# A change to a kernel

A Trainium2 kernel in Tile for eight cores. Each change is traced through the code before it is run; then its result is given, and at the end why.

## The inputs

From the reference program:

~~~python
kernel_name = 'mk_seq_postln_d1_jaxref_r8_450cb3'
_drawn_inputs = setup_float32
def setup_float32(seed: int=0):
    np.random.seed(seed)
    _w = jnp.asarray
    def _L0_attn_setup():
        import jax, jax.numpy as jnp
        import numpy as np
        import math
        EMBED_DIM = 128
        NUM_HEADS = 16
        HEAD_DIM = EMBED_DIM // NUM_HEADS
        key = jax.random.key(0)
        ks = jax.random.split(key, 5)
        B, S, D = (2, 256, EMBED_DIM)
        s = 1.0 / math.sqrt(D)
        x = jax.random.normal(ks[0], (B, S, D), dtype=jnp.float32)
        W_qkv = jax.random.normal(ks[1], (3 * D, D), dtype=jnp.float32) * s
        b_qkv = jax.random.normal(ks[2], (3 * D,), dtype=jnp.float32) * 0.01
        W_out = jax.random.normal(ks[3], (D, D), dtype=jnp.float32) * s
        b_out = jax.random.normal(ks[4], (D,), dtype=jnp.float32) * 0.01
        return {'x': x, 'W_qkv': W_qkv, 'b_qkv': b_qkv, 'W_out': W_out, 'b_out': b_out}
    _L0_attn_in = _L0_attn_setup()
    def _L0_ffn_setup():
        import jax, jax.numpy as jnp
        import numpy as np
        TOP_K = 8
        key = jax.random.key(0)
        ks = jax.random.split(key, 6)
        B, S, D, F, E = (2, 128, 128, 64, 64)
        x = jax.random.normal(ks[0], (B, S, D), dtype=jnp.float32)
        centroids = jax.random.normal(ks[1], (E, D), dtype=jnp.float32) * 0.05
        expert_biases = jnp.zeros((E,), dtype=jnp.float32)
        Ws_up = jax.random.normal(ks[2], (D, F), dtype=jnp.float32) / np.sqrt(D)
        Ws_down = jax.random.normal(ks[3], (F, D), dtype=jnp.float32) / np.sqrt(F)
        W_up = jax.random.normal(ks[4], (E, D, F), dtype=jnp.float32) / np.sqrt(D)
        W_down = jax.random.normal(ks[5], (E, F, D), dtype=jnp.float32) / np.sqrt(F)
        return {'x': x, 'centroids': centroids, 'expert_biases': expert_biases, 'Ws_up': Ws_up, 'Ws_down': Ws_down, 'W_up': W_up, 'W_down': W_down}
    _L0_ffn_in = _L0_ffn_setup()
    _d = {'L0_attn_x': _L0_attn_in['x'], 'L0_attn_W_qkv': _L0_attn_in['W_qkv'], 'L0_attn_b_qkv': _L0_attn_in['b_qkv'], 'L0_attn_W_out': _L0_attn_in['W_out'], 'L0_attn_b_out': _L0_attn_in['b_out'], 'L0_ffn_centroids': _L0_ffn_in['centroids'], 'L0_ffn_expert_biases': _L0_ffn_in['expert_biases'], 'L0_ffn_Ws_up': _L0_ffn_in['Ws_up'], 'L0_ffn_Ws_down': _L0_ffn_in['Ws_down'], 'L0_ffn_W_up': _L0_ffn_in['W_up'], 'L0_ffn_W_down': _L0_ffn_in['W_down']}
    _x0 = _d['L0_attn_x']
    _d['L0_attn_x'] = jax.random.normal(jax.random.fold_in(jax.random.key(0), 1), (4, 1024, 128), dtype=_x0.dtype)
    del _x0
    return _d
def setup_float32(seed=0):
    import zlib
    import numpy as np
    out = dict(_drawn_inputs(seed))
    spreads = {'L0_ffn_expert_biases': (0.0, 0.1)}
    factors = {}
    for name, (base, spread) in spreads.items():
        noise = np.random.default_rng([zlib.crc32(name.encode()), seed]).standard_normal(out[name].shape)
        drawn = base * np.exp(spread * noise) if base else spread * noise
        out[name] = jnp.asarray(drawn.astype(out[name].dtype))
    for name, factor in factors.items():
        out[name] = (out[name] * factor).astype(out[name].dtype)
    return out
def setup_inputs():
    return {k: jnp.asarray(v).astype(jnp.bfloat16) for k, v in setup_float32(0).items()}
~~~

## The kernel

This version passes the check below. Parts that the changes do not touch are left out, as marked.

~~~python
from collections import deque
from itertools import chain
import numpy as np
import ml_dtypes
import concourse.bass as bass
import concourse.tile as tile
from concourse import mybir
from concourse.masks import make_identity
BF = mybir.dt.bfloat16
F32 = mybir.dt.float32
ACTF = mybir.ActivationFunctionType
ALU = mybir.AluOpType
AX = mybir.AxisListType
ET = mybir.EngineType
S = 1024
H = 16
E = 64
NQ = 512
GROUPS = [(0, 256), (256, 128), (384, 128)]
NA = 384
MOE_ORDER = {ET.Activation}
DIST = [1e9] * H
KD = 12
KF = 25
DIAG_SHIFT = 48.0
RT8 = float(np.sqrt(8.0))
SAFE = 20.0
def input_shard_spec():
    return {"L0_attn_x": (("core_a", "core_b"), None, None)}
def _bf(a):
    return np.asarray(a, dtype=np.float32).astype(ml_dtypes.bfloat16)
def _tables():
    slopes = 2.0 ** (-0.5 * np.arange(H))
    ct = np.zeros((128, 3, 4), np.float32)
    tabs = np.zeros((128, S + NQ + 64), np.float32)
    u = np.arange(S)
    halves = (((u // 128) * 128).astype(np.float32), (u % 128).astype(np.float32))
    k = np.arange(128)
    d = np.abs(k[:, None] - k[None, :])
    mask = np.zeros((128, H, 128), np.float32)
    for h in range(H):
        t, g = divmod(h, 4)
        b = 32 * g
        v = slopes[h] * np.sqrt(8.0)
        shift = float(_bf(v * DIAG_SHIFT))
        mask[:, h, :] = np.exp(shift / np.sqrt(8.0) - slopes[h] * d)
        pieces = []
        for _ in range(3):
            p = float(_bf(v))
            pieces.append(p)
            v -= p
        ct[b + 8:b + 11, 0, t] = 1.0
        tabs[b:b + 8, S + NQ + 16 * t + h] = 1.0
        ct[b + 11, 0, t] = shift
        ct[b + 24, 0, t] = shift
        for w, sg in ((1, 1.0), (2, -1.0)):
            ct[b + 11, w, t] = -1.0
            ct[b + 24, w, t] = 1.0
        for i, p in enumerate(pieces):
            for j in range(2):
                ct[b + 18 + 2 * i + j, 0, t] = p
                tabs[b + 12 + 2 * i + j, :S] = halves[j]
                tabs[b + 18 + 2 * i + j, S:S + NQ] = -halves[j][:NQ]
                for w, sg in ((1, 1.0), (2, -1.0)):
                    ct[b + 12 + 2 * i + j, w, t] = sg * p
    pt = np.zeros((8, 128, 256), np.float32)
    for core in range(8):
        if core % 2 == 0:
            pt[core, :, :128] = np.eye(128)
        else:
            pt[core, :, 128:] = np.eye(128)[:, ::-1]
    return ct, _bf(tabs), _bf(mask), _bf(pt)
def _segments(q0, q1, hp):
    segs = []
    dist = max(DIST[hp], DIST[hp + 1])
    for kb in range(8):
        a = max(q0, int(max(-1e6, 128 * kb - dist)))
        b = min(q1, int(min(1e6, 128 * kb + 128 + dist)))
        if a >= b:
            continue
        cuts = sorted({a, b} | {x for x in (128 * kb, 128 * kb + 128) if a < x < b})
        for p, q in zip(cuts, cuts[1:]):
            kind = "m" if q <= 128 * kb else ("p" if p >= 128 * kb + 128 else "d")
            segs.append((kb, p, q, kind))
    return segs
def _units(segs, width=512):
    units, cur, used = [], [], 0
    for kb, a, b, kind in segs:
        while a < b:
            n = min(width - used, b - a)
            if n > 0:
                cur.append((kb, a, a + n, kind, used))
                used += n
                a += n
            if used == width:
                units.append((cur, used))
                cur, used = [], 0
    if cur:
        units.append((cur, used))
    return units
def kernel(tc, ins, outs):
# ... lines 102 to 112 left out
    cw_d = [nc.dram_tensor(f"cw_scratch{g}", [2, 32, n], BF) for g, (_, n) in enumerate(GROUPS[:-1])]
    with (
        tc.sbuf_pool(name="const", bufs=1) as cst,
        tc.sbuf_pool(name="work", bufs=2) as wk,
        tc.psum_pool(name="psS", bufs=3) as psS,
        tc.psum_pool(name="psO", bufs=1) as psO,
        tc.psum_pool(name="psM", bufs=1) as psM,
    ):
        def st(shape, dt, name):
            return cst.tile(shape, dt, name=name)
        xs = st([128, 8, 128], BF, "xs")
        pt = st([128, 256], BF, "pt")
        wq = st([128, 3, 128], BF, "wq")
        idb = st([128, 128], BF, "idb")
        ctab = st([128, 3, 4], F32, "ctab")
        tabs = st([128, S + NQ + 64], BF, "tabs")
        bcol = st([128, 2], BF, "bcol")
        idpad = st([128, 4, 128], BF, "idpad")
        mask = st([128, H, 128], BF, "mask")
        wo = st([128, 128], BF, "wo")
        bvc = st([128, 1], BF, "bvc")
# ... lines 134 to 160 left out
        nc.sync.dma_start(out=wd[:], in_=ins["L0_ffn_W_down"].rearrange("(i two) f d -> (two f) i d", two=2))
        wpad = st([128, 2, 4, 128], BF, "wpad")
        nc.vector.memset(wpad[:], 0.0)
        nc.vector.memset(idpad[:], 0.0)
        nc.vector.tensor_copy(
            idpad[:].rearrange("p t (g m) -> p (t g) m", m=32)[:, :, 0:8], idb[:].rearrange("p (h m) -> p h m", m=8)
        )
        vaug = st([128, 8, H, 32], BF, "vaug")
        nc.gpsimd.memset(vaug[:, 0:4], 1.0)
        nc.gpsimd.memset(vaug[:, 4:8], 1.0)
        nhalf = st([128, 4], F32, "nhalf")
        nc.gpsimd.memset(nhalf[:], -0.5)
        onev = st([16, 1], BF, "onev")
        nc.gpsimd.memset(onev[:], 1.0)
        flag = st([1, 1], mybir.dt.int32, "flag")
        sqq = st([128, 4, NQ], BF, "sqq")
        sqk = st([128, 4, S], BF, "sqk")
        warm = st([1, 8], F32, "warm")
        nc.vector.memset(warm[:], 0.0)
        idf = st([128, 128], F32, "idf")
        pf = st([128, 128], F32, "pf")
        cvec = st([128, 3, 4], F32, "cvec")
        xT = st([128, S], BF, "xT")
        qT = st([128, 2, 4, NQ], BF, "qT")
        kT = st([128, 4, S], BF, "kT")
        wvo = st([128, 2, 128], BF, "wvo")
        x1 = st([128, 4, 128], F32, "x1")
        x1T = st([128, NQ], F32, "x1T")
        x1b = st([128, NQ], BF, "x1b")
        cwT = st([64, NQ], BF, "cwT")
        res = st([128, 4, 128], BF, "res")
        sel = st([64, E, 64], BF, "sel")
        cenT = st([128, 64], F32, "cenT")
        biasb = st([128, 128], F32, "biasb")
        cwb = [st([128, 32, n], BF, f"cwb{g}") for g, (_, n) in enumerate(GROUPS[:-1])]
        at = [st([128, n // 128, H, 8], BF, f"at{g}") for g, (_, n) in enumerate(GROUPS)]
        osb = [st([128, 4, n], F32, f"osb{g}") for g, (_, n) in enumerate(GROUPS)]
        def s_tile(name):
            return psS.tile([128, 2, 512], F32, name=name, tag="S")
        sus = []
        for g, (c0, n) in enumerate(GROUPS):
            for t in range(4):
                ua = _units(_segments(c0, c0 + n, 4 * t))
                ub = _units(_segments(c0, c0 + n, 4 * t + 2))
                m = max(len(ua), len(ub))
                for i in range(m):
                    sus.append((g, t, [u[i] if i < len(u) else None for u in (ua, ub)], i == 0, i == m - 1))
        first = {}
        lastu = {}
        for i, (g, t, us, _, _) in enumerate(sus):
            for hh in range(2):
                if us[hh] is not None:
                    lastu[(g, t, hh)] = i
        def scores(i):
            g, t, us, _, _ = sus[i]
            tiles = []
            work = [[], []]
            for hh in range(2):
                if us[hh] is None:
                    tiles.append(None)
                    continue
                sp = s_tile("sp")
                tiles.append(sp)
                for kb, a, b, kind, off in us[hh][0]:
                    for e in range(2):
                        work[hh].append((sp[:, e, off:off + b - a], 32 * (2 * hh + e), kb, a, b, kind))
            for j in range(0, max(len(w) for w in work), 2):
                for hh in range(2):
                    for o, r0, kb, a, b, kind in work[hh][j:j + 2]:
                        kk = KD if kind == "d" else KF
                        nc.tensor.matmul(
                            o, lhsT=kT[r0:r0 + kk, t, kb * 128:(kb + 1) * 128],
                            rhs=qT[r0:r0 + kk, 1 if kind == "m" else 0, t, a:b],
                            start=True, stop=True,
                        )
            return tiles
        def exps(i, tiles):
            g, t, us, _, _ = sus[i]
            ps = []
            for hh in range(2):
                if us[hh] is None:
                    ps.append(None)
                    continue
                unit, used = us[hh]
                p = wk.tile([128, 2, 512], BF, name="p", tag="p", bufs=8)
                nc.scalar.activation(p[:, :, 0:used], tiles[hh][:, :, 0:used], ACTF.Exp, scale=float(1.0 / RT8))
                ps.append(p)
            return ps
        def masks(i, ps):
            g, t, us, _, _ = sus[i]
            for hh in range(2):
                if us[hh] is None:
                    continue
                hp = 4 * t + 2 * hh
                p = ps[hh]
                for kb, a, b, kind, off in us[hh][0]:
                    if kind == "d":
                        m0 = a - 128 * kb
                        nc.vector.tensor_mul(
                            p[:, :, off:off + b - a], p[:, :, off:off + b - a], mask[:, hp:hp + 2, m0:m0 + b - a]
                        )
        def exact_attention():
            dist = wk.tile([128, 128], F32, name="dist", tag="dist", bufs=1)
            nc.sync.dma_start(out=dist[:], in_=dist_d[:, :])
            for t in range(4):
                lm = wk.tile([128, 4, 128], F32, name="lm", tag="lm", bufs=1)
                for gi in range(4):
                    slope = 2.0 ** (-0.5 * (4 * t + gi))
                    shift = float(_bf(slope * np.sqrt(8.0) * DIAG_SHIFT)) / RT8
                    nc.vector.tensor_scalar(lm[:, gi, :], dist[:], -slope, shift, op0=ALU.mult, op1=ALU.add)
                for jj in range(4):
                    o = psO.tile([128, 4, 32], F32, name="xo", tag="O")
                    for gi in range(4):
                        r0 = 32 * gi
                        sp = s_tile("xs")
                        for kb in range(8):
                            kk = KD if kb == jj else KF
                            nc.tensor.matmul(
                                sp[:, kb // 4, (kb % 4) * 128:(kb % 4 + 1) * 128],
                                lhsT=qT[r0:r0 + kk, 1 if kb > jj else 0, t, jj * 128:(jj + 1) * 128],
                                rhs=kT[r0:r0 + kk, t, kb * 128:(kb + 1) * 128], start=True, stop=True,
                            )
                        sb = wk.tile([128, 8, 128], F32, name="xsb", tag="xsb", bufs=1)
                        nc.vector.tensor_scalar(
                            sb[:].rearrange("p k n -> p (k n)"), sp[:].rearrange("p a n -> p (a n)"), 1.0 / RT8, None, op0=ALU.mult
                        )
                        nc.vector.tensor_add(sb[:, jj, :], sb[:, jj, :], lm[:, gi, :])
                        mx = wk.tile([128, 1], F32, name="xmx", tag="xmx")
                        nc.vector.tensor_reduce(mx[:], sb[:].rearrange("p k n -> p (k n)"), axis=AX.X, op=ALU.max, negate=True)
                        p = wk.tile([128, 2, 512], BF, name="p", tag="p", bufs=8)
                        pk = p[:].rearrange("p a (k n) -> p (a k) n", n=128)
                        nc.scalar.activation(pk, sb[:], ACTF.Exp, bias=mx[:])
                        tp = psS.tile([128, 8, 128], BF, name="xtp", tag="S")
                        for kb in range(8):
                            nc.tensor.transpose(tp[:, kb, :], pk[:, kb, :], idb[:])
                        p2 = wk.tile([128, 2, 512], BF, name="p", tag="p", bufs=8)
                        p2k = p2[:].rearrange("p a (k n) -> p (a k) n", n=128)
                        nc.vector.tensor_copy(p2k, tp[:])
                        for kb in range(8):
                            nc.tensor.matmul(
                                o[:, gi, :], lhsT=p2k[:, kb, :], rhs=vaug[:, kb, 4 * t + gi, :], start=kb == 0, stop=kb == 7
                            )
                    oc = wk.tile([128, 128], F32, name="xoc", tag="xoc", bufs=1)
                    nc.vector.tensor_copy(oc[:], o[:].rearrange("p h m -> p (h m)"))
                    ot = psM.tile([128, 128], F32, name="xot", tag="M")
                    nc.tensor.transpose(ot[:], oc[:], idf[:])
                    for g, (c0, n) in enumerate(GROUPS):
                        if c0 <= jj * 128 < c0 + n:
                            nc.vector.tensor_copy(osb[g][:, t, jj * 128 - c0:jj * 128 - c0 + 128], ot[:])
            norm_t(0, 0, 2)
            for g in range(len(GROUPS) - 1):
                for _ in fill_post(g):
                    pass
        oacc = {}
        def pvs(i, ps):
            g, t, us, fst, lst = sus[i]
            c0, n = GROUPS[g]
            if fst:
                oacc[0] = psO.tile([128, n], F32, name="o", tag="O")
            o = oacc[0]
            work = [[], []]
            for hh in range(2):
                if us[hh] is None:
                    continue
                merged = []
                for kb, a, b, kind, off in us[hh][0]:
                    if merged and merged[-1][0] == kb and merged[-1][2] == a:
                        merged[-1][2] = b
                    else:
                        merged.append([kb, a, b, off])
                for mi, (kb, a, b, off) in enumerate(merged):
                    last = lastu[(g, t, hh)] == i and mi == len(merged) - 1
                    for e in range(2):
                        work[hh].append((kb, a, b, off, 2 * hh + e, e, last))
            for j in range(0, max(len(w) for w in work), 2):
                for hh in range(2):
                    for kb, a, b, off, gi, e, last in work[hh][j:j + 2]:
                        key = (g, t, gi)
                        nc.tensor.matmul(
                            o[32 * gi:32 * gi + 32, a - c0:b - c0],
                            lhsT=vaug[:, kb, 4 * t + gi, :], rhs=ps[hh][:, e, off:off + b - a],
                            start=key not in first, stop=last, skip_group_check=True,
                            tile_position=(0, 32 * gi),
                        )
                        first[key] = True
            if lst:
                nc.vector.tensor_copy(osb[g][:, t, :], o[:])
        with tc.manual_schedule(engines={ET.PE, ET.Activation, ET.DVE}):
            nc.scalar.activation(warm[:], warm[:], ACTF.Exp)
            wT = psM.tile([128, 3, 128], BF, name="wT", tag="M")
# ... lines 351 to 359 left out
            for half in range(2):
                xp = s_tile("xp")[:, 0, :]
                xps.append(xp)
                for j in range(4):
                    b = half * 4 + j
                    o = xp[:, j * 128:(j + 1) * 128]
                    nc.tensor.matmul(o, lhsT=xs[:, b, :], rhs=pt[:, 0:128], start=True, stop=False)
                    nc.tensor.matmul(o, lhsT=xs[:, 7 - b, :], rhs=pt[:, 128:256], start=False, stop=True)
                if half == 0:
                    nc.vector.tensor_copy(xT[:, 0:256], xps[0][:, 0:256])
                    nc.vector.tensor_copy(xT[:, 256:512], xps[0][:, 256:512])
                    bp = psO.tile([128, 4, 2], F32, name="bp", tag="O")
                    for t in range(4):
                        nc.tensor.matmul(bp[:, t, :], lhsT=idpad[:, t, :], rhs=bcol[:], start=True, stop=True)
                    for w, a in ((0, 1), (1, 0), (2, 0)):
                        nc.vector.tensor_add(cvec[:, w, :], ctab[:, w, :], bp[:, :, a])
                    k0 = s_tile("k0")
                    for c in (0, 256):
                        nc.tensor.matmul(k0[:, 0, c:c + 256], lhsT=wpad[:, 1, 0, :], rhs=xT[:, c:c + 256], start=True, stop=True)
                        nc.tensor.matmul(k0[:, 1, c:c + 256], lhsT=wpad[:, 0, 0, :], rhs=xT[:, c:c + 256], start=True, stop=True)
            nc.scalar.copy(xT[:, 512:1024], xps[1])
            def evac_k(t, ps, c0, a, b):
                nc.vector.scalar_tensor_tensor(
                    kT[:, t, c0 + a:c0 + b], ps[:, a:b], cvec[:, 0, t:t + 1], tabs[:, c0 + a:c0 + b], op0=ALU.add, op1=ALU.add
                )
            def proj_k(t, c0, ps):
                nc.tensor.matmul(ps, lhsT=wpad[:, 1, t, :], rhs=xT[:, c0:c0 + 512], start=True, stop=True)
                evac_k(t, ps, c0, 0, 512)
            def evac_q(t, ps, w, a, b):
                nc.vector.scalar_tensor_tensor(
                    qT[:, w, t, a:b], ps[:, a:b], cvec[:, 1 + w, t:t + 1], tabs[:, S + a:S + b],
                    op0=ALU.add, op1=ALU.add if w == 0 else ALU.subtract,
                )
            def proj_v(half, ps):
                for j in range(4):
                    kb = half * 4 + j
                    nc.tensor.matmul(
                        ps[:, j * 128:(j + 1) * 128], lhsT=xT[:, kb * 128:(kb + 1) * 128], rhs=wvo[:, 0, :], start=True, stop=True
                    )
                nc.vector.tensor_copy(
                    vaug[:, half * 4:half * 4 + 4, :, 0:8], ps.rearrange("p (b h m) -> p b h m", b=4, m=8)
                )
            q0 = k0[:, 1, :]
            evac_k(0, k0[:, 0, :], 0, 0, 256)
            for w in range(2):
                evac_q(0, q0, w, 0, 256)
            tiles = scores(0)
            evac_k(0, k0[:, 0, :], 0, 256, 512)
            m1 = psM.tile([128, 512], F32, name="m1", tag="M")
            proj_v(0, m1[:])
            for w in range(2):
                evac_q(0, q0, w, 256, 512)
            def fill_setup():
                ps = psM.tile([128, 512], F32, name="f", tag="M")
                proj_k(0, 512, ps[:])
                nc.vector.tensor_copy(idf[:], idb[:])
                yield
                ps = psM.tile([128, 512], F32, name="f", tag="M")
                proj_v(1, ps[:])
                yield
                for t in range(1, 4):
                    ps = psM.tile([128, 512], F32, name="f", tag="M")
                    proj_k(t, 0, ps[:])
                    yield
                    ps = psM.tile([128, 512], F32, name="f", tag="M")
                    nc.tensor.matmul(ps[:], lhsT=wpad[:, 0, t, :], rhs=xT[:, 0:512], start=True, stop=True)
                    for w in range(2):
                        evac_q(t, ps[:], w, 0, 512)
                    yield
                    ps = psM.tile([128, 512], F32, name="f", tag="M")
                    proj_k(t, 512, ps[:])
                    yield
                for t in range(4):
                    nc.gpsimd.tensor_mul(sqq[:, t, :], qT[:, 0, t, :], qT[:, 0, t, :])
                    nc.gpsimd.tensor_mul(sqk[:, t, :], kT[:, t, :], kT[:, t, :])
                nc.vector.tensor_add(pf[:], pt[:, 0:128], pt[:, 128:256])
                nc.gpsimd.tensor_copy(sel[:], idb[0:64, 0:64].unsqueeze(2).broadcast_to([64, E, 64]))
                ps = psM.tile([128, 128], BF, name="f", tag="M")
                nc.tensor.transpose(ps[:], wo[:], idb[:])
                nc.vector.tensor_copy(wvo[:, 1, :], ps[:])
                bvr = wk.tile([128, 128], BF, name="bvr", tag="bvr")
                nc.vector.tensor_copy(bvr[:], bvc[:].broadcast_to([128, 128]))
                yield
                ps = psM.tile([128, 128], F32, name="f", tag="M")
                nc.tensor.matmul(ps[:], lhsT=bvr[:], rhs=wvo[:, 1, :], start=True, stop=True)
                nc.vector.tensor_add(biasb[:], ps[:], boutb[:])
                yield
                ps = psM.tile([128, 64], BF, name="f", tag="M")
                nc.tensor.transpose(ps[:], cen[:], idb[0:64, 0:64])
                nc.vector.tensor_copy(cenT[:], ps[:])
                yield
                norm_t(0, 0, 2)
                yield
                yield from guard()
            def guard():
                onesb = tabs[:, S + NQ:].rearrange("p (t h) -> p t h", t=4)
                top = wk.tile([16, 4], F32, name="gtop", tag="gtop")
                for i, sq in enumerate((sqq, sqk[:, :, 0:512], sqk[:, :, 512:1024])):
                    ps = psM.tile([16, 512], F32, name="f", tag="M")
                    for t in range(4):
                        nc.tensor.matmul(ps[:], lhsT=onesb[:, t, :], rhs=sq[:, t, :], start=t == 0, stop=t == 3)
                    nc.vector.tensor_reduce(top[:, i:i + 1], ps[:], axis=AX.X, op=ALU.max)
                    yield
                nc.vector.tensor_max(top[:, 1:2], top[:, 1:2], top[:, 2:3])
                nc.vector.tensor_mul(top[:, 3:4], top[:, 0:1], top[:, 1:2])
                ok = wk.tile([16, 1], BF, name="ok", tag="ok")
                nc.vector.tensor_scalar(ok[:], top[:, 3:4], 8.0 * SAFE * SAFE, None, op0=ALU.is_le)
                ps = psM.tile([1, 1], F32, name="f", tag="M")
                nc.tensor.matmul(ps[:], lhsT=ok[:], rhs=onev[:], start=True, stop=True)
                nc.vector.tensor_copy(flag[:], ps[:])
                yield
            def norm_t(g, ta, tb):
                nt = GROUPS[g][1] // 128
                m = tb - ta
                ot = psM.tile([128, nt, m, 128], F32, name="ot", tag="M")
                for t in range(ta, tb):
                    for j in range(nt):
                        nc.tensor.transpose(ot[:, j, t - ta, :], osb[g][:, t, j * 128:(j + 1) * 128], idf[:])
                ov = ot[:].rearrange("p j t (g m) -> p j (t g) m", m=32)
                rden = wk.tile([128, nt, 4 * m, 1], F32, name="rden", tag="rden")
                nc.vector.reciprocal(rden[:], ov[:, :, :, 8:9])
                nc.vector.tensor_mul(
                    at[g][:, :, 4 * ta:4 * tb, :], ov[:, :, :, 0:8], rden[:].broadcast_to([128, nt, 4 * m, 8])
                )
            def fill_post(g):
                c0, n = GROUPS[g]
                nt = n // 128
                j0 = c0 // 128
                norm_t(g, 0 if nt == 1 else 2, 4)
                yield 1
                aT = psM.tile([128, nt, 128], BF, name="aT", tag="M")
                for j in range(nt):
                    nc.tensor.transpose(aT[:, j, :], at[g][:, j].rearrange("p h m -> p (h m)"), idb[:])
                attT = wk.tile([128, nt, 128], BF, name="attT", tag="attT")
                nc.vector.tensor_copy(attT[:], aT[:])
                yield
                z = psM.tile([128, nt, 128], F32, name="z", tag="M")
                for j in range(nt):
                    jj = j0 + j
                    nc.tensor.matmul(z[:, j, :], lhsT=pt[:, 0:128], rhs=xs[:, jj, :], start=True, stop=False)
                    nc.tensor.matmul(z[:, j, :], lhsT=pt[:, 128:256], rhs=xs[:, 7 - jj, :], start=False, stop=False)
                    nc.tensor.matmul(z[:, j, :], lhsT=attT[:, j, :], rhs=wvo[:, 1, :], start=False, stop=True)
                zsb = wk.tile([128, nt, 128], F32, name="zsb", tag="zsb")
                nc.vector.tensor_add(zsb[:], z[:], biasb[:].unsqueeze(1).broadcast_to([128, nt, 128]))
                stats = wk.tile([128, nt, 6], F32, name="stats", tag="stats")
                mv = wk.tile([128, nt, 2], F32, name="mv", tag="mv")
# ... lines 506 to 514 left out
                xt = psM.tile([128, nt, 128], F32, name="xt", tag="M")
# ... lines 516 to 520 left out
                af = psM.tile([128, nt, E], F32, name="af", tag="M")
# ... lines 522 to 525 left out
                bi = wk.tile([128, nt, E], F32, name="bi", tag="bi")
                nc.vector.tensor_add(bi[:], af[:], ebias[:].unsqueeze(1).broadcast_to([128, nt, E]))
                top = wk.tile([128, nt, 8], F32, name="top", tag="top")
                rep = wk.tile([128, nt, E], F32, name="rep", tag="rep")
# ... lines 530 to 534 left out
                msk = wk.tile([128, nt, E], F32, name="msk", tag="msk")
                nc.vector.tensor_tensor(msk[:], rep[:], bi[:], op=ALU.not_equal)
                yield
                sg = wk.tile([128, nt, E], F32, name="sg", tag="sg")
                nc.scalar.activation(sg[:], af[:], ACTF.Tanh, scale=0.5)
                w2 = wk.tile([128, nt, E], F32, name="w2", tag="w2")
                nc.vector.tensor_scalar(sg[:], sg[:], 0.5, 0.5, op0=ALU.mult, op1=ALU.add)
                nc.vector.tensor_mul(w2[:], sg[:], msk[:])
                sm = wk.tile([128, nt, 1], F32, name="sm", tag="sm")
                nc.vector.tensor_reduce(sm[:], w2[:], axis=AX.X, op=ALU.add)
                nc.vector.tensor_scalar(sm[:], sm[:], 1e-8, None, op0=ALU.add)
                nc.vector.reciprocal(sm[:], sm[:])
                cw = wk.tile([128, nt, E], BF, name="cw", tag="cw")
                nc.vector.tensor_mul(cw[:], w2[:], sm[:].broadcast_to([128, nt, E]))
                yield 2
                cT = psM.tile([64, nt, 128], BF, name="cT", tag="M")
                for j in range(nt):
                    nc.tensor.transpose(cT[:, j, :], cw[:, j, :], idb[:])
                nc.vector.tensor_copy(cwT[:, c0:c0 + n], cT[:].rearrange("p j q -> p (j q)"))
                if g < len(GROUPS) - 1:
                    nc.sync.dma_start(out=cw_d[g][:, :, :].rearrange("two i n -> i two n"), in_=cwT[:, c0:c0 + n])
                    for e2 in range(2):
                        nc.sync.dma_start(
                            out=cwb[g][64 * e2:64 * e2 + 64].rearrange("p i n -> p (i n)"),
                            in_=cw_d[g][e2].rearrange("i n -> (i n)").unsqueeze(0).partition_broadcast(64),
                        )
                yield
            def rstd_of(mv, nt):
                vpe = wk.tile([128, nt], F32, name="vpe", tag="vpe")
                nc.vector.tensor_scalar(vpe[:], mv[:, :, 1], 1e-5, None, op0=ALU.add)
                rstd = wk.tile([128, nt], F32, name="rstd", tag="rstd")
                nc.gpsimd.tensor_tensor(rstd[:], vpe[:], nhalf[:, 0:nt], op=ALU.pow)
                return rstd
            fill = fill_setup()
            pend = deque()
            def retire():
                i, ps = pend.popleft()
                pvs(i, ps)
                if i + 1 == len(sus) or sus[i + 1][0] != sus[i][0]:
                    return fill_post(sus[i][0])
                return iter(())
            more = None
            for i in range(len(sus)):
                ps = exps(i, tiles)
                if len(pend) == 2:
                    fill = chain(fill, retire())
                more = next(fill, None) if more != 2 else 1
                if i + 1 < len(sus):
                    tiles = scores(i + 1)
                if more == 1:
                    more = next(fill, None)
                masks(i, ps)
                pend.append((i, ps))
            last = [retire() for _ in range(len(pend))][-1]
            for _ in fill:
                pass
            fill = last
        safe = nc.values_load(flag[:], min_val=0, max_val=16)
        with tc.If(safe < 16):
            exact_attention()
        with tc.manual_schedule(engines=MOE_ORDER):
            def norm_out(dn, j0, nt):
                stats = wk.tile([128, nt, 6], F32, name="stats2", tag="stats2")
                mv = wk.tile([128, nt, 2], F32, name="mv2", tag="mv2")
                for j in range(nt):
                    nc.vector.bn_stats(stats[:, j, :], dn[:, j, :])
                    nc.vector.bn_aggr(mv[:, j, :], stats[:, j, :])
                rstd = rstd_of(mv, nt)
                yield
                for j in range(nt):
                    nc.vector.tensor_scalar(
                        res[:, j0 + j, :], dn[:, j, :], mv[:, j, 0:1], rstd[:, j:j + 1], op0=ALU.subtract, op1=ALU.mult
                    )
            lastg = len(GROUPS) - 1
            mu = [(0, u) for u in range(8)] + [(1, 0), (1, 1)] + [(2, u) for u in range(4)] + [(1, 2), (1, 3)]
            dn_a = psO.tile([128, NA], F32, name="dna", tag="O")
            dn_b = {}
            def shared(g0, c0, n):
                sh = s_tile("sh")[0:64, 0, 0:n]
                nc.tensor.matmul(sh, lhsT=wsu[:], rhs=x1b[:, c0:c0 + n], start=True, stop=True)
                shs = wk.tile([64, n], BF, name=f"shs{g0}", tag=f"shs{g0}", bufs=1)
                nc.scalar.activation(shs[:], sh, ACTF.Silu)
                return shs
            def up(k):
# ... lines 619 to 628 left out
                hs = wk.tile([128, npu, n], BF, name="hs", tag="hs", bufs=5)
                nc.scalar.activation(hs[:], uv, ACTF.Silu)
                return hs
            def gate(k, hs):
# ... lines 633 to 635 left out
                gs = wk.tile([128, npu, n], BF, name="gs", tag="gs", bufs=4)
# ... lines 637 to 664 left out
            def fill_out(g):
                c0, n = GROUPS[g]
                ds = wk.tile([128, n], F32, name="dsa", tag="dsa", bufs=2)
                nc.vector.tensor_add(ds[:], dn_a[:, c0:c0 + n], x1T[:, c0:c0 + n])
                yield
                dt = s_tile("dta")[:, 0, 0:n].rearrange("p (j d) -> p j d", d=128)
                for j in range(n // 128):
                    nc.tensor.transpose(dt[:, j, :], ds[:, j * 128:(j + 1) * 128], idf[:])
                yield from norm_out(dt, c0 // 128, n // 128)
                send(g)
                yield
            def open_b(shs):
                dn = psM.tile([128, 1, 128], F32, name="dnb", tag="M")
                nc.tensor.matmul(dn[:, 0, :], lhsT=pf[:], rhs=x1[:, NA // 128, :], start=True, stop=False, skip_group_check=True)
                nc.tensor.matmul(dn[:, 0, :], lhsT=shs[:], rhs=wsd[:], start=False, stop=False, skip_group_check=True)
                dn_b[0] = dn
            def moe(fill):
                hold = 0
                def step():
                    nonlocal hold
                    if hold:
                        hold = 0
                    else:
                        with tc.high_priority():
                            hold = next(fill, None) == 2
# ... lines 690 to 697 left out
                def fill_out_b():
                    yield from norm_out(dn_b[0], NA // 128, 1)
                    send(lastg)
                    yield
                def finish():
                    nonlocal outs_
                    k, gs = prev.popleft()
                    down(k, gs)
                    g = mu[k][0]
                    left[g] -= 1
                    if left[g] == 0:
                        outs_ = chain(outs_, fill_out_b() if g == lastg else fill_out(g))
# ... lines 710 to 732 left out
            def send(k):
                ev, (c0, n) = every[k], GROUPS[k]
                cc.remote_dma_broadcast_einops(
                    ev[:], res[:].rearrange("p j d -> p (j d)")[:, c0:c0 + n],
                    remote_sem=cc.sems[k], repeat="R p f -> S p R f",
                )
            def store(cc, k):
                ev, (c0, n) = every[k], GROUPS[k]
                cc.wait_inc(cc.sems[k], 16, acquire=[ev[:]])
                for j in range(n // 128):
                    jj = c0 // 128 + j
                    for hf in range(2):
                        dj = jj if hf == 0 else 3 - jj
                        src = ev[:, :, j * 128:(j + 1) * 128].rearrange("p (b hf) d -> p b hf d", hf=2)
                        (nc.sync if hf == 0 else nc.scalar).dma_start(out=o4[:, :, hf, dj, :], in_=src[:, :, hf, :])
# ... lines 748 to 753 left out
~~~

## The check

Each version is built for the chip and then run in the instruction-level simulator with its race detector on. The run must end, and the outputs must be finite and agree with the reference within bounds. A version can fail by a data race, a semaphore race, a deadlock, NaN or inf, wrong values, a read of memory that it has not written, or a refusal by the build. The simulator fills memory that was never written with NaN and refuses most reads of bytes that still belong to an earlier tile. Tile gives a tile its slot at its first write; tiles of one tag take their slots in the order in which the code first writes them, while other ready work may be reordered; a deadlock over slots is found when the kernel is built. The race detector takes semaphore waits and drains, with what follows from them, as order. Queue order serves between TensorE's matmuls and transposes, except in the row-tile case below; on another engine it does not order a compute instruction's write after an earlier compute instruction's read, whatever the distance. It also counts as data races, when nothing orders them, two engines on one PSUM bank and 32-partition quadrant, reads included; two matmuls from different row tiles of one tiling mode into one bank and quadrant; and two Pool instructions in which different Q7 cores both read or both write the same 16 partitions, the cores being counted from each operand's start partition. A wait on an engine's compute instruction covers its earlier compute instructions. Most reads of SBUF or PSUM bytes last written under another tensor's name are refused, padding included.

## Change 1, to the kernel above

~~~diff
--- before.py
+++ after.py
@@ -19,12 +19,15 @@
 GROUPS = [(0, 256), (256, 128), (384, 128)]
 NA = 384
 MOE_ORDER = {ET.Activation}
-DIST = [1e9] * H
-KD = 12
-KF = 25
-DIAG_SHIFT = 48.0
+KD = 8
+KF = 20
 RT8 = float(np.sqrt(8.0))
-SAFE = 20.0
+SHIFT = 16.0
+SMAX = 66.0
+DEN_LO = float(np.exp(-8.0 - SHIFT))
+DEN_HI = float(np.exp(80.0))
+DIST = [(SMAX + 8.0 + 24.0) * 2.0 ** (0.5 * h) for h in range(H)]
+NB = 6
 def input_shard_spec():
     return {"L0_attn_x": (("core_a", "core_b"), None, None)}
 def _bf(a):
@@ -32,7 +35,7 @@
 def _tables():
     slopes = 2.0 ** (-0.5 * np.arange(H))
     ct = np.zeros((128, 3, 4), np.float32)
-    tabs = np.zeros((128, S + NQ + 64), np.float32)
+    tabs = np.zeros((128, S + NQ + 2 * NB), np.float32)
     u = np.arange(S)
     halves = (((u // 128) * 128).astype(np.float32), (u % 128).astype(np.float32))
     k = np.arange(128)
@@ -42,27 +45,18 @@
         t, g = divmod(h, 4)
         b = 32 * g
         v = slopes[h] * np.sqrt(8.0)
-        shift = float(_bf(v * DIAG_SHIFT))
-        mask[:, h, :] = np.exp(shift / np.sqrt(8.0) - slopes[h] * d)
-        pieces = []
-        for _ in range(3):
+        mask[:, h, :] = np.exp(-slopes[h] * d)
+        if h < NB:
+            tabs[b:b + 8, S + NQ + NB * t + h] = 1.0
+        for i in range(3):
             p = float(_bf(v))
-            pieces.append(p)
             v -= p
-        ct[b + 8:b + 11, 0, t] = 1.0
-        tabs[b:b + 8, S + NQ + 16 * t + h] = 1.0
-        ct[b + 11, 0, t] = shift
-        ct[b + 24, 0, t] = shift
-        for w, sg in ((1, 1.0), (2, -1.0)):
-            ct[b + 11, w, t] = -1.0
-            ct[b + 24, w, t] = 1.0
-        for i, p in enumerate(pieces):
             for j in range(2):
-                ct[b + 18 + 2 * i + j, 0, t] = p
-                tabs[b + 12 + 2 * i + j, :S] = halves[j]
-                tabs[b + 18 + 2 * i + j, S:S + NQ] = -halves[j][:NQ]
+                ct[b + 14 + 2 * i + j, 0, t] = p
+                tabs[b + 8 + 2 * i + j, :S] = halves[j]
+                tabs[b + 14 + 2 * i + j, S:S + NQ] = -halves[j][:NQ]
                 for w, sg in ((1, 1.0), (2, -1.0)):
-                    ct[b + 12 + 2 * i + j, w, t] = sg * p
+                    ct[b + 8 + 2 * i + j, w, t] = sg * p
     pt = np.zeros((8, 128, 256), np.float32)
     for core in range(8):
         if core % 2 == 0:
@@ -125,7 +119,7 @@
         wq = st([128, 3, 128], BF, "wq")
         idb = st([128, 128], BF, "idb")
         ctab = st([128, 3, 4], F32, "ctab")
-        tabs = st([128, S + NQ + 64], BF, "tabs")
+        tabs = st([128, S + NQ + 2 * NB], BF, "tabs")
         bcol = st([128, 2], BF, "bcol")
         idpad = st([128, 4, 128], BF, "idpad")
         mask = st([128, H, 128], BF, "mask")
@@ -170,11 +164,16 @@
         nc.gpsimd.memset(vaug[:, 4:8], 1.0)
         nhalf = st([128, 4], F32, "nhalf")
         nc.gpsimd.memset(nhalf[:], -0.5)
-        onev = st([16, 1], BF, "onev")
+        onev = st([128, 1], BF, "onev")
         nc.gpsimd.memset(onev[:], 1.0)
+        nshift = st([128, 1], F32, "nshift")
+        nc.gpsimd.memset(nshift[:], -SHIFT)
+        attT2 = st([128, 1, 128], BF, "attT2")
+        okn = st([NB, 1], BF, "okn")
+        dens = st([128, 4, H, 1], F32, "dens")
         flag = st([1, 1], mybir.dt.int32, "flag")
-        sqq = st([128, 4, NQ], BF, "sqq")
-        sqk = st([128, 4, S], BF, "sqk")
+        sqq = st([128, 2, NQ], BF, "sqq")
+        sqk = st([128, 2, S], BF, "sqk")
         warm = st([1, 8], F32, "warm")
         nc.vector.memset(warm[:], 0.0)
         idf = st([128, 128], F32, "idf")
@@ -243,7 +242,7 @@
                     continue
                 unit, used = us[hh]
                 p = wk.tile([128, 2, 512], BF, name="p", tag="p", bufs=8)
-                nc.scalar.activation(p[:, :, 0:used], tiles[hh][:, :, 0:used], ACTF.Exp, scale=float(1.0 / RT8))
+                nc.scalar.activation(p[:, :, 0:used], tiles[hh][:, :, 0:used], ACTF.Exp, bias=nshift[:], scale=float(1.0 / RT8))
                 ps.append(p)
             return ps
         def masks(i, ps):
@@ -266,8 +265,7 @@
                 lm = wk.tile([128, 4, 128], F32, name="lm", tag="lm", bufs=1)
                 for gi in range(4):
                     slope = 2.0 ** (-0.5 * (4 * t + gi))
-                    shift = float(_bf(slope * np.sqrt(8.0) * DIAG_SHIFT)) / RT8
-                    nc.vector.tensor_scalar(lm[:, gi, :], dist[:], -slope, shift, op0=ALU.mult, op1=ALU.add)
+                    nc.vector.tensor_scalar(lm[:, gi, :], dist[:], -slope, None, op0=ALU.mult)
                 for jj in range(4):
                     o = psO.tile([128, 4, 32], F32, name="xo", tag="O")
                     for gi in range(4):
@@ -311,6 +309,9 @@
             for g in range(len(GROUPS) - 1):
                 for _ in fill_post(g):
                     pass
+            norm_t(2, 0, 3)
+            for _ in pre_post(2):
+                pass
         oacc = {}
         def pvs(i, ps):
             g, t, us, fst, lst = sus[i]
@@ -429,7 +430,7 @@
                     ps = psM.tile([128, 512], F32, name="f", tag="M")
                     proj_k(t, 512, ps[:])
                     yield
-                for t in range(4):
+                for t in range(2):
                     nc.gpsimd.tensor_mul(sqq[:, t, :], qT[:, 0, t, :], qT[:, 0, t, :])
                     nc.gpsimd.tensor_mul(sqk[:, t, :], kT[:, t, :], kT[:, t, :])
                 nc.vector.tensor_add(pf[:], pt[:, 0:128], pt[:, 128:256])
@@ -448,26 +449,34 @@
                 nc.tensor.transpose(ps[:], cen[:], idb[0:64, 0:64])
                 nc.vector.tensor_copy(cenT[:], ps[:])
                 yield
-                norm_t(0, 0, 2)
-                yield
                 yield from guard()
             def guard():
-                onesb = tabs[:, S + NQ:].rearrange("p (t h) -> p t h", t=4)
-                top = wk.tile([16, 4], F32, name="gtop", tag="gtop")
+                onesb = tabs[:, S + NQ:].rearrange("p (t h) -> p t h", t=2)
+                top = wk.tile([NB, 4], F32, name="gtop", tag="gtop")
                 for i, sq in enumerate((sqq, sqk[:, :, 0:512], sqk[:, :, 512:1024])):
-                    ps = psM.tile([16, 512], F32, name="f", tag="M")
-                    for t in range(4):
-                        nc.tensor.matmul(ps[:], lhsT=onesb[:, t, :], rhs=sq[:, t, :], start=t == 0, stop=t == 3)
+                    ps = psM.tile([NB, 512], F32, name="f", tag="M")
+                    for t in range(2):
+                        nc.tensor.matmul(ps[:], lhsT=onesb[:, t, :], rhs=sq[:, t, :], start=t == 0, stop=t == 1)
                     nc.vector.tensor_reduce(top[:, i:i + 1], ps[:], axis=AX.X, op=ALU.max)
                     yield
                 nc.vector.tensor_max(top[:, 1:2], top[:, 1:2], top[:, 2:3])
                 nc.vector.tensor_mul(top[:, 3:4], top[:, 0:1], top[:, 1:2])
-                ok = wk.tile([16, 1], BF, name="ok", tag="ok")
-                nc.vector.tensor_scalar(ok[:], top[:, 3:4], 8.0 * SAFE * SAFE, None, op0=ALU.is_le)
+                nc.vector.tensor_scalar(okn[:], top[:, 3:4], 8.0 * SMAX * SMAX, None, op0=ALU.is_le)
+            def check():
+                dv = dens[:].rearrange("p j h o -> p (j h o)")
+                lo = wk.tile([128, 4 * H], F32, name="lo", tag="lo", bufs=1)
+                nc.vector.tensor_scalar(lo[:], dv, DEN_LO, None, op0=ALU.is_ge)
+                both = wk.tile([128, 4 * H], F32, name="both", tag="both", bufs=1)
+                cnt = wk.tile([128, 1], F32, name="cnt", tag="cnt", bufs=1)
+                nc.vector.scalar_tensor_tensor(
+                    both[:], dv, DEN_HI, lo[:], op0=ALU.is_le, op1=ALU.mult, accum_out=cnt[:]
+                )
+                cntb = wk.tile([128, 1], BF, name="cntb", tag="cntb", bufs=1)
+                nc.vector.tensor_copy(cntb[:], cnt[:])
                 ps = psM.tile([1, 1], F32, name="f", tag="M")
-                nc.tensor.matmul(ps[:], lhsT=ok[:], rhs=onev[:], start=True, stop=True)
+                nc.tensor.matmul(ps[:], lhsT=okn[:], rhs=onev[0:NB], start=True, stop=False)
+                nc.tensor.matmul(ps[:], lhsT=cntb[:], rhs=onev[:], start=False, stop=True)
                 nc.vector.tensor_copy(flag[:], ps[:])
-                yield
             def norm_t(g, ta, tb):
                 nt = GROUPS[g][1] // 128
                 m = tb - ta
@@ -478,21 +487,32 @@
                 ov = ot[:].rearrange("p j t (g m) -> p j (t g) m", m=32)
                 rden = wk.tile([128, nt, 4 * m, 1], F32, name="rden", tag="rden")
                 nc.vector.reciprocal(rden[:], ov[:, :, :, 8:9])
+                j0 = GROUPS[g][0] // 128
+                nc.vector.tensor_copy(dens[:, j0:j0 + nt, 4 * ta:4 * tb, :], ov[:, :, :, 8:9])
                 nc.vector.tensor_mul(
                     at[g][:, :, 4 * ta:4 * tb, :], ov[:, :, :, 0:8], rden[:].broadcast_to([128, nt, 4 * m, 8])
                 )
+            def pre_post(g):
+                nt = GROUPS[g][1] // 128
+                norm_t(g, {0: 2, 1: 0, 2: 3}[g], 4)
+                if g == 2:
+                    check()
+                yield 1
+                aT = psM.tile([128, nt, 128], BF, name="aT", tag="M")
+                for j in range(nt):
+                    nc.tensor.transpose(aT[:, j, :], at[g][:, j].rearrange("p h m -> p (h m)"), idb[:])
+                attT = attT2 if g == 2 else wk.tile([128, nt, 128], BF, name="attT", tag="attT")
+                nc.vector.tensor_copy(attT[:], aT[:])
+                return attT
             def fill_post(g):
                 c0, n = GROUPS[g]
                 nt = n // 128
                 j0 = c0 // 128
-                norm_t(g, 0 if nt == 1 else 2, 4)
-                yield 1
-                aT = psM.tile([128, nt, 128], BF, name="aT", tag="M")
-                for j in range(nt):
-                    nc.tensor.transpose(aT[:, j, :], at[g][:, j].rearrange("p h m -> p (h m)"), idb[:])
-                attT = wk.tile([128, nt, 128], BF, name="attT", tag="attT")
-                nc.vector.tensor_copy(attT[:], aT[:])
-                yield
+                if g == 2:
+                    attT = attT2
+                else:
+                    attT = yield from pre_post(g)
+                    yield
                 z = psM.tile([128, nt, 128], F32, name="z", tag="M")
                 for j in range(nt):
                     jj = j0 + j
@@ -551,14 +571,17 @@
                 for j in range(nt):
                     nc.tensor.transpose(cT[:, j, :], cw[:, j, :], idb[:])
                 nc.vector.tensor_copy(cwT[:, c0:c0 + n], cT[:].rearrange("p j q -> p (j q)"))
-                if g < len(GROUPS) - 1:
+                if g == 0:
+                    spread(g)
+                yield
+            def spread(g):
+                    c0, n = GROUPS[g]
                     nc.sync.dma_start(out=cw_d[g][:, :, :].rearrange("two i n -> i two n"), in_=cwT[:, c0:c0 + n])
                     for e2 in range(2):
                         nc.sync.dma_start(
                             out=cwb[g][64 * e2:64 * e2 + 64].rearrange("p i n -> p (i n)"),
                             in_=cw_d[g][e2].rearrange("i n -> (i n)").unsqueeze(0).partition_broadcast(64),
                         )
-                yield
             def rstd_of(mv, nt):
                 vpe = wk.tile([128, nt], F32, name="vpe", tag="vpe")
                 nc.vector.tensor_scalar(vpe[:], mv[:, :, 1], 1e-5, None, op0=ALU.add)
@@ -570,8 +593,11 @@
             def retire():
                 i, ps = pend.popleft()
                 pvs(i, ps)
-                if i + 1 == len(sus) or sus[i + 1][0] != sus[i][0]:
-                    return fill_post(sus[i][0])
+                g, t, _, _, lst = sus[i]
+                if lst and (g, t) in ((0, 1), (2, 2)):
+                    norm_t(g, 0, t + 1)
+                if lst and t == 3 and g < 2:
+                    return fill_post(g)
                 return iter(())
             more = None
             for i in range(len(sus)):
@@ -585,14 +611,18 @@
                     more = next(fill, None)
                 masks(i, ps)
                 pend.append((i, ps))
-            last = [retire() for _ in range(len(pend))][-1]
+            while pend:
+                retire()
             for _ in fill:
                 pass
-            fill = last
-        safe = nc.values_load(flag[:], min_val=0, max_val=16)
-        with tc.If(safe < 16):
+            for _ in pre_post(2):
+                pass
+            fill = fill_post(2)
+        safe = nc.values_load(flag[:], min_val=0, max_val=128 * 4 * H + NB)
+        with tc.If(safe < 128 * 4 * H + NB):
             exact_attention()
         with tc.manual_schedule(engines=MOE_ORDER):
+            spread(1)
             def norm_out(dn, j0, nt):
                 stats = wk.tile([128, nt, 6], F32, name="stats2", tag="stats2")
                 mv = wk.tile([128, nt, 2], F32, name="mv2", tag="mv2")
~~~

### Trace

1. Diff hunks in order.
 - Constants: `KD` 12→8, `KF` 25→20, `DIST` finite, new `SHIFT`, `SMAX`, `DEN_LO/HI`, `NB`.
 - `_tables`: rows repacked, shift rows gone, mask rescaled, `tabs` narrowed to S+NQ+12.
 - New const tiles `nshift`, `attT2`, `okn`, `dens`; `onev` grows; `sqq`, `sqk` halve.
 - `exps` gains `bias=nshift[:]`.
 - `exact_attention`: `lm` loses its shift; `norm_t(2,0,3)` and `pre_post(2)` are added.
 - `fill_setup`: two squares instead of four; `norm_t(0,0,2)` is removed.
 - `guard` covers six heads; new `check`, with a PSUM tile of tag M.
 - `norm_t` writes `dens`; `pre_post` is split from `fill_post`; `spread` is split out.
 - `retire` calls `norm_t` directly; the tail drains `pend` and runs `pre_post(2)`; the flag bound is 8198.

2. Table rows. Do the 20 rows still give the distance term? K rows 8..13 hold `halves` and rows 14..19 hold `p`; Q rows 8..13 hold `sg * p` and rows 14..19 hold minus the halves, subtracted for w=1. The products are p(k−q) for w=0 and p(q−k) for w=1, negative in kinds "p" and "m". Diagonal segments use 8 rows and the mask `np.exp(-slopes[h] * d)`. Every probability carries the same exp(−16), which cancels in normalisation. The last guard column is S+NQ+6·1+5, inside the 12 added. This is consistent.

3. `DIST`. The factor is 66+8+24 = 98, so a pair uses its odd head: hp=0: 138.6; hp=2: 277.2; hp=4: 554.4; hp=6: 1108.7. Trip counts now change. Group 0 (q 0..256):
 - t=0, hp=0: kb0 256, kb1 256, kb2 from 117: 139, kb3 from 245: 11, kb4 none. Sum 662, two units.
 - t=0, hp=2: kb0, kb1, kb2 256 each, kb3 from 106: 150, kb4 from 234: 22. Sum 940, two units.
 - t=1: hp=4 sums to 1494, three units; hp=6 gives 2048, four units.
 - t=2 and t=3: four units each.
 So `sus` for group 0 is t=0 at indices 0,1; t=1 at 2..5; t=2 at 6..9; t=3 at 10..13. With the old `DIST`, t=0 held 8·256/512 = four units, indices 0..3.

4. Does the shortened t=0 outrun the projections? The writers of `kT[:, t]` and `qT[:, :, t]` for t≥1 are only in `fill_setup`: `proj_k(t, 0, ps[:])`, then the two `evac_q(t, ps[:], w, 0, 512)`, then `proj_k(t, 512, ps[:])`, each followed by a plain `yield`. Before the loop only t=0 is written, by `evac_k(0, ...)` and `evac_q(0, ...)`. The hidden lines 351–359 stand before the definitions of `evac_k` and `evac_q` and before `xT` is formed by the printed matmuls, so they cannot supply these.

 Loop by hand, using `more = next(fill, None) if more != 2 else 1` and then `tiles = scores(i + 1)`:
 - i=0: fill step 1 is `proj_k(0, 512, ...)`; it yields None, so there is no second step. `scores(1)` is t=0, whose kb4 is ready.
 - i=1: fill step 2 is `proj_v(1, ps[:])`; it yields None. `scores(2)` is sus[2] = (0, 1, ...), so t=1.
 - i=2: fill step 3 is `proj_k(1, 0, ...)`, the first write of `kT[:, 1]`.
 - i=3: fill step 4 writes `qT[:, :, 1]`.
 Thus `scores(2)` issues `lhsT=kT[r0:r0 + kk, t, ...]`, `rhs=qT[r0:r0 + kk, ..., t, a:b]` with t=1 before either operand has been written.

 Under the old table `scores(4)` was the first t=1 call, at i=3, after steps 3 and 4. That schedule was exactly just in time, and it has lost two trips.

5. Can scheduling repair that order? PE and DVE run inside `tc.manual_schedule(engines={ET.PE, ET.Activation, ET.DVE})`, and dependencies follow the code's order: the matmul comes first, so the later evacuation is only a write after a read. Nothing makes the matmul wait for it. Neither tile is prefilled; the memsets cover `wpad`, `idpad`, `vaug` and constants. `kT` and `qT` already have slots from the t=0 writes, so the bytes belong to these tiles but were never written. They are in the `const` pool, bufs=1, each under its own name, so no earlier tile supplied the bytes. The read is certain on every schedule.

6. Later trips. `scores(6)` starts t=2 at i=5, where fill step 6 is `proj_k(2, 0)`; its Q projection is step 7 at i=6. So `qT[:, :, 2]` is also read unwritten. `scores(10)` (t=3) comes at i=9, step 10 being Q of t=3, so that one is ready. The fault repeats for t=2 and not for t=3.

7. Partial columns in `pvs`. The first matmul of each `gi` sets start and clears the bits of its bank and quadrant; later columns find clear bits and overwrite, as the Trainium skill's PSUM page describes. Each `gi` has its own quadrant, and every q column gets its own diagonal block. Narrow segments such as 11 columns are safe.

8. PSUM sizes and tag M. `norm_t` shapes: g0 nt·m = 2·2, g1 1·4, g2 1·3 and 1·1, all at most 2 KiB. `norm_t(0, 0, 2)` at the retirement of index 5 (i=7) falls between `fill_setup` steps, which use up their M tiles before yielding. `norm_t(2, 0, 3)` comes at i=29 (index 27 of 30). Whether `fill_post` then holds an M tile is unsettled because part of it is left out; the visible `af` case has its Tanh as the next resumed instruction, needing only the already supplied `exps(29)`, so that case forms no cycle.

9. `dens` and `check`. All four j and 16 heads are written by `norm_t` before `check`: g0 in two halves, g1 from `fill_post(1)` drained by `for _ in fill`, g2 as 0..3 and 3..4. The flag total is 128·64+6 = 8198, equal to the bound. Counts up to 64 are exact in bf16. `okn` is written by `guard`, also drained first. `onev[0:NB]` and `okn` both start at partition 0. Discarded returns in `while pend: retire()` are only for group 2, since the last two units are (2,3).

10. `nshift` is a [128,1] F32 bias written by a GpSimd memset before its first read; a pointer bias is legal on ScalarE. `spread(1)` moves after the branch and reads `cwT`, whose group 1 columns `fill` has written by then.

11. Weighing. Steps 2 and 7–10 give no certain fault. Steps 4 and 5 give one that is met at the third score unit: t=1 reads `kT` and `qT` before their projections. The same read would meet the NaN fill. The forecast names the read of never-written memory as the first event.

Verdict before the run: it reads memory that it has not written, or goes out of bounds (chance of passing: 3 in 100).

### Result

The version read memory that it had not written, or went out of bounds.

~~~text
concourse.bass_interp.WorkerFailure: Worker process crashed during simulation: 1 (exit code 1), 2 (exit code 1), 3 (exit code 1), 4 (exit code 1), 5 (exit code 1), 6 (exit code 1), 7 (exit code 1), 8 (exit code 1)
Worker 1 raised RuntimeError: Attempt to read data for sbuf tensor kT_176 (id: 41) accessed memory that's uninitialized
(The other workers' errors are in this exception's `raised`, and on stderr.)
~~~

## Trying a fix

Steps 4 to 6 found this fault. The message's uninitialized `kT_176` is the `kT` operand of `scores(2)`, issued at i=1 before `proj_k(1, 0, ps[:])`. A repair that keeps the unit list must supply both t=1 projections there and keep every later projection and `proj_v(1, ps[:])` ahead of its first reader.

~~~diff
--- before.py
+++ after.py
@@ -416,11 +416,9 @@
                 nc.vector.tensor_copy(idf[:], idb[:])
                 yield
-                ps = psM.tile([128, 512], F32, name="f", tag="M")
-                proj_v(1, ps[:])
-                yield
                 for t in range(1, 4):
                     ps = psM.tile([128, 512], F32, name="f", tag="M")
                     proj_k(t, 0, ps[:])
-                    yield
+                    if t > 1:
+                        yield
                     ps = psM.tile([128, 512], F32, name="f", tag="M")
                     nc.tensor.matmul(ps[:], lhsT=wpad[:, 0, t, :], rhs=xT[:, 0:512], start=True, stop=True)
@@ -428,4 +426,8 @@
                         evac_q(t, ps[:], w, 0, 512)
                     yield
+                    if t == 1:
+                        ps = psM.tile([128, 512], F32, name="f", tag="M")
+                        proj_v(1, ps[:])
+                        yield
                     ps = psM.tile([128, 512], F32, name="f", tag="M")
                     proj_k(t, 512, ps[:])
@@ -434,4 +436,5 @@
                     nc.gpsimd.tensor_mul(sqq[:, t, :], qT[:, 0, t, :], qT[:, 0, t, :])
                     nc.gpsimd.tensor_mul(sqk[:, t, :], kT[:, t, :], kT[:, t, :])
+                yield
                 nc.vector.tensor_add(pf[:], pt[:, 0:128], pt[:, 128:256])
                 nc.gpsimd.tensor_copy(sel[:], idb[0:64, 0:64].unsqueeze(2).broadcast_to([64, E, 64]))
~~~

K and Q of t=1 now come at i=1, V at i=2 before `pvs(1)` at i=3, and `proj_k(1, 512, ...)` at i=3 before `scores(4)`. K and Q of t=2 are complete at i=5, those of t=3 at i=8. The added `yield` leaves later fill steps on their old trips, so no new overlap of M tiles arises. The main risk is a hidden fault in the new check or the tail, which the first crash kept from running. Chance of passing: 77 in 100.

The patched version passed the check.

The run confirms that the patched order passes the simulator; nothing was run on a chip. The patch cures the fault and keeps finite `DIST`, but gives up the trip between K and Q of t=1. The forecast's "complete at i=5" and "at i=8" hold for Q only: `proj_k(t, 512, ps[:])` follows at i=6 and i=9. The added `yield` was not tested alone. By the same count, projecting t=1 before the loop should serve too (not run).

## Why change 1 failed

The check's rule decides: an ordinary matmul may not read unwritten bytes, and one placed before the projection in the code cannot wait for it. The four t=0 units of the passing kernel protected these lines, since they put `scores(4)` at i=3, after the Q step of t=1. A chip is harmed too: the matmul multiplies whatever SBUF holds (not run).

The trace in hindsight. The forecast before the first run was right. Step 4 decided it, on the counts of step 3. Recounted: 256+256+139+11 = 662, 768+150+22 = 940, 1494 for hp=4, and 14+8+8 = 30 units, which confirms i=29 in step 8.

The result settles steps 4 and 5 on `kT`. It does not settle the second fault of step 6, `qT[:, :, 2]` read by `scores(6)` before its projection. The patched version lacks that fault, with Q of t=2 at i=5 before `scores(6)`, but no run showed it alone. The trace missed a further read of the same kind: `scores(4)`, issued at i=3, reads kb4 and kb5 of t=1, while `proj_k(1, 512, ps[:])` is fill step 5 at i=4. So moving only the lower K half and Q of t=1 forward would not have been enough; the patch also brings this projection to i=3, before `scores(4)`.

The pass bears out steps 2, 7, 9 and 10 as far as the simulator exercises them. Step 8's doubt over tag M rested on left-out lines of `fill_post`. The added `yield` keeps the later trips as they were, and the patched version built, so no slot deadlock arises there.

To carry over. When a change to a table shortens the unit list that paces an interleaved producer, recount at which trip each consumer first reads and whether its producer's fill step comes earlier.
